# Regrouping of the x loads and output stores by chunk, and later placement of the FFN weight preparation

A Trainium2 kernel in raw Bass, reviewed for correctness before it was run.

## The reference

~~~python
import numpy as np
import jax
import jax.numpy as jnp
def _softmax(x, axis=-1):
    return jax.nn.softmax(x, axis=axis)
def _gelu(x):
    return jax.nn.gelu(x, approximate=True)
def _silu(x):
    return jax.nn.silu(x)
def _sigmoid(x):
    return jax.nn.sigmoid(x)
def _layernorm(x, axis=-1, eps=1e-05):
    m = jnp.mean(x, axis=axis, keepdims=True)
    v = jnp.var(x, axis=axis, keepdims=True)
    return (x - m) / jnp.sqrt(v + eps)
def _scatter_add(tgt, idx, src, axis=0):
    return tgt.at[idx].add(src)
def _segment_sum(src, seg, n):
    return jax.ops.segment_sum(src, seg, n)
kernel_name = 'mk_sandwich_d1_jaxref_r8_a57384'
def setup_inputs(seed: int=0):
    np.random.seed(seed)
    _w = jnp.asarray
    def _L0_attn_setup():
        import jax, jax.numpy as jnp
        import numpy as np
        B, S, D = (8, 256, 128)
        key = jax.random.key(seed)
        k1, k2, k3, k4 = jax.random.split(key, 4)
        x = jax.random.normal(k1, (B, S, D), dtype=jnp.float32)
        W0 = jax.random.normal(k2, (D, D), dtype=jnp.float32) / jnp.sqrt(jnp.float32(D))
        Wkv = jax.random.normal(k3, (2 * D, D), dtype=jnp.float32) / jnp.sqrt(jnp.float32(D))
        bkv = jax.random.normal(k4, (2 * D,), dtype=jnp.float32) * 0.01
        eta = jnp.float32(0.1)
        return {'x': x, 'W0': W0, 'Wkv': Wkv, 'bkv': bkv, 'eta': eta}
    _L0_attn_in = _L0_attn_setup()
    def _L0_ffn_setup():
        import jax, jax.numpy as jnp
        import numpy as np
        DIM = 128
        HIDDEN = 384
        SCALE = 1.0 / 127.0
        def _dequant(w_int, dtype):
            return w_int.astype(dtype) * jnp.asarray(SCALE, dtype)
        key = jax.random.key(seed)
        k_x, k_g, k_u, k_d = jax.random.split(key, 4)
        x = jax.random.normal(k_x, (4, 256, DIM), dtype=jnp.float32)
        w_gate = jax.random.randint(k_g, (HIDDEN, DIM), -127, 128, dtype=jnp.int32)
        w_up = jax.random.randint(k_u, (HIDDEN, DIM), -127, 128, dtype=jnp.int32)
        w_down = jax.random.randint(k_d, (DIM, HIDDEN), -127, 128, dtype=jnp.int32)
        return {'x': x, 'w_gate': w_gate, 'w_up': w_up, 'w_down': w_down}
    _L0_ffn_in = _L0_ffn_setup()
    _d = {'L0_attn_x': _L0_attn_in['x'], 'L0_attn_W0': _L0_attn_in['W0'], 'L0_attn_Wkv': _L0_attn_in['Wkv'], 'L0_attn_bkv': _L0_attn_in['bkv'], 'L0_attn_eta': _L0_attn_in['eta'], 'L0_ffn_w_gate': _L0_ffn_in['w_gate'], 'L0_ffn_w_up': _L0_ffn_in['w_up'], 'L0_ffn_w_down': _L0_ffn_in['w_down']}
    _x0 = _d['L0_attn_x']
    _d['L0_attn_x'] = jax.random.normal(jax.random.fold_in(jax.random.key(seed), 1), (16, 256, 128), dtype=_x0.dtype)
    del _x0
    return _d
def reference(L0_attn_x, L0_attn_W0, L0_attn_Wkv, L0_attn_bkv, L0_attn_eta, L0_ffn_w_gate, L0_ffn_w_up, L0_ffn_w_down):
    def _L0_attn_ref(x, W0, Wkv, bkv, eta):
        import jax, jax.numpy as jnp
        import numpy as np
        B, S, D = (8, 256, 128)
        b, s, d = x.shape
        v = jnp.einsum('bsd,ed->bse', x, Wkv[d:, :]) + bkv[d:]
        scale = 2.0 / (b * d)
        def step(W, inp):
            xt, vt = inp
            y = xt @ W.T
            err = y - vt
            gW = scale * (err.T @ xt)
            return (W - eta * gW, y)
        xs = jnp.swapaxes(x, 0, 1)
        vs = jnp.swapaxes(v, 0, 1)
        _, ys = jax.lax.scan(step, W0, (xs, vs))
        return jnp.swapaxes(ys, 0, 1)
    def _L0_ffn_ref(x, w_gate, w_up, w_down):
        import jax, jax.numpy as jnp
        import numpy as np
        DIM = 128
        HIDDEN = 384
        SCALE = 1.0 / 127.0
        def _dequant(w_int, dtype):
            return w_int.astype(dtype) * jnp.asarray(SCALE, dtype)
        wg = _dequant(w_gate, x.dtype)
        wu = _dequant(w_up, x.dtype)
        wd = _dequant(w_down, x.dtype)
        gate = jnp.einsum('bsd,hd->bsh', x, wg)
        up = jnp.einsum('bsd,hd->bsh', x, wu)
        h = jax.nn.silu(gate) * up
        return jnp.einsum('bsh,dh->bsd', h, wd)
    x = L0_attn_x
    x = x + _layernorm(_L0_attn_ref(_layernorm(x, axis=-1), L0_attn_W0, L0_attn_Wkv, L0_attn_bkv, L0_attn_eta), axis=-1)
    x = x + _layernorm(_L0_ffn_ref(_layernorm(x, axis=-1), L0_ffn_w_gate, L0_ffn_w_up, L0_ffn_w_down), axis=-1)
    return x
_drawn_inputs = setup_inputs
def setup_inputs(seed=0):
    import zlib
    import numpy as np
    out = dict(_drawn_inputs(seed))
    spreads = {}
    factors = {'L0_attn_bkv': 64.0}
    for name, (base, spread) in spreads.items():
        noise = np.random.default_rng([zlib.crc32(name.encode()), seed]).standard_normal(out[name].shape)
        drawn = base * np.exp(spread * noise) if base else spread * noise
        out[name] = jnp.asarray(drawn.astype(out[name].dtype))
    for name, factor in factors.items():
        out[name] = (out[name] * factor).astype(out[name].dtype)
    return out
~~~

## The kernel before

This version passed the check below.

~~~python
from contextlib import ExitStack
import concourse.bass as bass
from concourse import mybir
F32 = mybir.dt.float32
F32R = mybir.dt.float32r
I32 = mybir.dt.int32
ALU = mybir.AluOpType
ACT = mybir.ActivationFunctionType
AX_X = mybir.AxisListType.X
def ttt_swiglu_kernel(nc, x, w0, wkv, bkv, eta, w_gate, w_up, w_down, out):
    BATCH, SEQ, D = x.shape
    HIDDEN = w_gate.shape[0]
    P = 128
    assert D == P and P % BATCH == 0 and HIDDEN % P == 0
    TS = P // BATCH
    CHUNKS = SEQ // TS
    GC = 2
    GROUPS = CHUNKS // GC
    HT = HIDDEN // P
    RING = 3
    assert TS == 8 and HT == 3 and CHUNKS % GC == 0
    EPS = 1e-5
    QSCALE = 1.0 / 127.0
    INV_SQRT_D = float(D) ** -0.5
    NSQ_COLS = P - 2 * BATCH
    MSQ_AT = 2 * BATCH
    HALF = P // 2
    LOADS = [(0, GC), (GC, 4 * GC), (4 * GC, CHUNKS)]
    with ExitStack() as ctx:
        def sb(name, shape, dt=F32):
            return ctx.enter_context(nc.sbuf_tensor(name, shape, dt))
        def psum(name, shape):
            return ctx.enter_context(nc.psum_tensor(name, shape, F32))
        def sem(name):
            return ctx.enter_context(nc.semaphore(name))
        X = sb("X", [P, CHUNKS, D])
        mean_var = sb("mean_var", [P, RING, GC, 2])
        neg_mean = sb("neg_mean", [P, CHUNKS])
        neg_mean_scaled = sb("neg_mean_scaled", [P, CHUNKS])
        rstd1 = sb("rstd1", [P, CHUNKS])
        shift1 = sb("shift1", [P, CHUNKS])
        raw_stats = sb("raw_stats", [P, RING, GC, 6])
        ident = sb("ident", [P, P])
        center = sb("center", [P, P])
        mask_m = sb("mask_m", [P, GC, P])
        mask_n = sb("mask_n", [P, GC, P])
        eps_col = sb("eps_col", [P, GC])
        neg_half = sb("neg_half", [P, GC])
        table_probe = sb("table_probe", [P, GC])
        eta_col = sb("eta_col", [P, 1])
        neg_c = sb("neg_c", [P, 1])
        w0_rows = sb("w0_rows", [P, D])
        wv_rows = sb("wv_rows", [P, D])
        bias = sb("bias", [P, D])
        bias_mean = sb("bias_mean", [P, 1])
        bias_hi = sb("bias_hi", [P, D], F32R)
        bias_lo = sb("bias_lo", [P, D], F32R)
        bias_parts = sb("bias_parts", [P, D], F32R)
        half_ones = sb("half_ones", [P, P], F32R)
        half_ones_f = sb("half_ones_f", [P, P])
        UT = sb("UT", [P, D])
        WvT = sb("WvT", [P, D])
        gate_i = sb("gate_i", [P, HT, D], I32)
        up_i = sb("up_i", [P, HT, D], I32)
        down_i = sb("down_i", [P, HIDDEN], I32)
        gate_f = sb("gate_f", [P, HT, D])
        up_f = sb("up_f", [P, HT, D])
        down_f = sb("down_f", [P, HIDDEN])
        gateT = sb("gateT", [P, HT, P], F32R)
        upT = sb("upT", [P, HT, P], F32R)
        downT = sb("downT", [P, HT, D])
        xn = [sb(f"xn{k}", [P, GC, D]) for k in range(RING)]
        XT = [sb(f"XT{k}", [P, GC, P]) for k in range(RING)]
        TT = [sb(f"TT{k}", [P, GC, P]) for k in range(RING)]
        M = sb("M", [P, GC, P])
        N = sb("N", [P, GC, P])
        Nsq = sb("Nsq", [P, GC, P])
        Qs = sb("Qs", [P, GC, HALF])
        R = sb("R", [P, D])
        E = sb("E", [P, D])
        y = [sb(f"y{k}", [P, GC, D]) for k in range(RING)]
        xn3 = sb("xn3", [P, GC, D])
        x3hi = sb("x3hi", [P, GC * P], F32R)
        x3lo = sb("x3lo", [P, GC * P], F32R)
        silu = [sb(f"silu{t}", [P, GC * P]) for t in range(HT)]
        h = [sb(f"h{t}", [P, GC, P]) for t in range(HT)]
        squares = {i: sb(f"squares{i}", [P, GC, D]) for i in (2, 3, 4)}
        var1 = [sb(f"var1_{k}", [P, GC]) for k in range(RING)]
        meansq = {i: [sb(f"meansq{i}_{k}", [P, GC]) for k in range(RING)] for i in (2, 3, 4)}
        meansq_eps = {i: [sb(f"meansq_eps{i}_{k}", [P, GC]) for k in range(RING)] for i in (2, 3, 4)}
        rstd = {i: [sb(f"rstd{i}_{k}", [P, GC]) for k in range(RING)] for i in (2, 3, 4)}
        ps_tgn = psum("ps_tgn", [P, 4, P])
        ps_pq = psum("ps_pq", [P, 4, P])
        ps_chain = psum("ps_chain", [P, 4, P])
        ps_y = [psum(f"ps_y{j}", [P, 4, P]) for j in range(GC)]
        ps_gate = psum("ps_gate", [P, 4, P])
        ps_up = psum("ps_up", [P, 4, P])
        ps_down = psum("ps_down", [P, 4, P])
        x_loaded = [sem(f"x_loaded{i}") for i in range(len(LOADS))]
        attn_params_loaded = sem("attn_params_loaded")
        ffn_params_loaded = sem("ffn_params_loaded")
        stored = sem("stored")
        consts = sem("consts")
        scaled = sem("scaled")
        setup_psum = sem("setup_psum")
        u_updated = sem("u_updated")
        wv_ready = sem("wv_ready")
        ffn_psum = sem("ffn_psum")
        ffn_float = sem("ffn_float")
        ffn_ready = sem("ffn_ready")
        raw_done, mean_done = sem("raw_done"), sem("mean_done")
        neg_mean_done = sem("neg_mean_done")
        var1_done, rstd1_done, shift1_done = sem("var1_done"), sem("rstd1_done"), sem("shift1_done")
        xn_done = sem("xn_done")
        xt_psum, xt_done = sem("xt_psum"), sem("xt_done")
        gram_psum, m_done, n_done = sem("gram_psum"), sem("m_done"), sem("n_done")
        nsq_psum, nsq_done = sem("nsq_psum"), sem("nsq_done")
        im_done = sem("im_done")
        p_psum, p_added = sem("p_psum"), sem("p_added")
        q_psum, q_done = sem("q_psum"), sem("q_done")
        qq_psum, t_done = sem("qq_psum"), sem("t_done")
        r_psum, r_done = sem("r_psum"), sem("r_done")
        e_psum, e_done = sem("e_psum"), sem("e_done")
        du_psum = sem("du_psum")
        y_psum, y_done = sem("y_psum"), sem("y_done")
        sq_done = {i: sem(f"sq{i}_done") for i in (2, 3, 4)}
        sq_eps_done = {i: sem(f"sq{i}_eps_done") for i in (2, 3, 4)}
        rstd_done = {i: sem(f"rstd{i}_done") for i in (2, 3, 4)}
        x2_done, xn3_done = sem("x2_done"), sem("xn3_done")
        xn3_psum, x3hi_done, x3lo_done = sem("xn3_psum"), sem("x3hi_done"), sem("x3lo_done")
        gate_psum, up_psum = sem("gate_psum"), sem("up_psum")
        silu_done, h_done = sem("silu_done"), sem("h_done")
        down_psum = sem("down_psum")
        out_done = sem("out_done")
        def has(b, off):
            return not isinstance(b, int) or 0 <= b + off < GROUPS
        def at(b, value):
            return isinstance(b, int) and b == value
        def reached(eng, semaphore, value):
            if not isinstance(value, int) or value > 0:
                eng.wait_ge(semaphore, value)
        def run_steps(eng, step, ahead, behind):
            first_full, last_full = behind, GROUPS - 1 - ahead
            rounds = (last_full - first_full + 1) // RING
            for b in range(-ahead, first_full):
                step(b, b % RING)
            with eng.Fori(0, rounds) as i:
                for s in range(RING):
                    step(i * RING + (first_full + s), (first_full + s) % RING)
            for b in range(first_full + RING * rounds, GROUPS + behind):
                step(b, b % RING)
        x_rows = x.rearrange("b (n t) d -> t b n d", t=TS)
        out_rows = out.rearrange("b (n t) d -> t b n d", t=TS)
        block = ctx.enter_context(nc.Block())
        @block.sync
        def _(sp):
            def load_x(i):
                first, end = LOADS[i]
                for t in range(TS):
                    sp.dma_start(X[BATCH * t:BATCH * (t + 1), first:end, :],
                                 x_rows[t, :, first:end, :]).then_inc(x_loaded[i], 16)
            load_x(0)
            sp.dma_start(eta_col[:], eta.partition_broadcast(P)).then_inc(attn_params_loaded, 16)
            sp.dma_start(w0_rows[:], w0).then_inc(attn_params_loaded, 16)
            sp.dma_start(wv_rows[:], wkv[D:2 * D, :]).then_inc(attn_params_loaded, 16)
            sp.dma_start(bias[:], bkv[0, D:2 * D].partition_broadcast(P)).then_inc(attn_params_loaded, 16)
            load_x(1)
            sp.dma_start(gate_i[:], w_gate.rearrange("(t p) d -> p t d", p=P)).then_inc(ffn_params_loaded, 16)
            sp.dma_start(up_i[:], w_up.rearrange("(t p) d -> p t d", p=P)).then_inc(ffn_params_loaded, 16)
            sp.dma_start(down_i[:], w_down).then_inc(ffn_params_loaded, 16)
            load_x(2)
            with sp.Fori(0, GROUPS) as g:
                sp.wait_ge(out_done, g * GC + GC)
                for t in range(TS):
                    sp.dma_start(out_rows[t, :, bass.ds(g * GC, GC), :],
                                 X[BATCH * t:BATCH * (t + 1), bass.ds(g * GC, GC), :]).then_inc(stored, 16)
            sp.wait_ge(stored, 16 * TS * GROUPS)
        @block.gpsimd
        def _(pool):
            g = nc.gpsimd
            g.memset(ident[:], 0.0).then_inc(consts, 1)
            g.memset(mask_m[:], 1.0).then_inc(consts, 1)
            g.memset(mask_n[:], 1.0).then_inc(consts, 1)
            g.memset(eps_col[:], EPS).then_inc(consts, 1)
            g.memset(neg_half[:], -0.5).then_inc(consts, 1)
            g.memset(Nsq[:, :, NSQ_COLS:P], 0.0).then_inc(consts, 1)
            g.memset(half_ones_f[:], 2.0 / P).then_inc(consts, 1)
            pool.wait_ge(consts, 7)
            g.affine_select(out=ident[:], in_=ident[:], compare_op=ALU.not_equal, fill=1.0, base=0,
                            pattern=[[-1, P]], channel_multiplier=1).then_inc(consts, 1)
            v = mask_m[:].rearrange("p c (j i) -> p c j i", i=BATCH)
            g.affine_select(out=v, in_=v, compare_op=ALU.is_gt, fill=0.0, base=0,
                            pattern=[[0, GC], [BATCH, TS], [0, BATCH]], channel_multiplier=-1).then_inc(consts, 1)
            v = mask_n[:].rearrange("p c (j i) -> p c j i", i=BATCH)
            g.affine_select(out=v, in_=v, compare_op=ALU.is_ge, fill=0.0, base=-BATCH,
                            pattern=[[0, GC], [-BATCH, TS], [0, BATCH]], channel_multiplier=1).then_inc(consts, 1)
            def inverse_root(i, c, k):
                pool.wait_ge(sq_done[i], c * GC + GC)
                g.tensor_tensor(meansq_eps[i][k][:], meansq[i][k][:], eps_col[:], ALU.add).then_inc(sq_eps_done[i], 1)
                pool.wait_ge(sq_eps_done[i], c + 1)
                g.tensor_tensor(rstd[i][k][:], meansq_eps[i][k][:], neg_half[:], ALU.pow).then_inc(rstd_done[i], 1)
            def step(b, k):
                k1, k2 = (k - 1) % RING, (k - 2) % RING
                if has(b, -1):
                    inverse_root(2, b - 1, k1)
                if has(b, 3):
                    a = b + 3
                    cols = bass.ds(a * GC, GC)
                    pool.wait_ge(mean_done, a * GC + GC)
                    g.tensor_tensor(var1[k][:], mean_var[:, k, :, 1], eps_col[:], ALU.add).then_inc(var1_done, 1)
                    pool.wait_ge(var1_done, a + 1)
                    g.tensor_tensor(rstd1[:, cols], var1[k][:], neg_half[:], ALU.pow).then_inc(rstd1_done, 1)
                    pool.wait_ge(rstd1_done, a + 1)
                    pool.wait_ge(neg_mean_done, 2 * a + 2)
                    g.tensor_tensor(shift1[:, cols], neg_mean[:, cols], rstd1[:, cols], ALU.mult).then_inc(shift1_done, 1)
                if has(b, -1):
                    inverse_root(3, b - 1, k1)
                if has(b, 2):
                    a = b + 2
                    ident_both = ident[:].unsqueeze(1).to_broadcast([P, GC, P])
                    pool.wait_ge(m_done, a + 1)
                    g.tensor_tensor(TT[k1][:, :, :], M[:], ident_both, ALU.add).then_inc(im_done, 1)
                if has(b, -2):
                    inverse_root(4, b - 2, k2)
            run_steps(pool, step, 3, 2)
        @block.scalar
        def _(act):
            s = nc.scalar
            def square_sum(i, c, j, k, src, shift=0.0):
                s.activation(squares[i][:, j, :], src, ACT.Square, bias=shift, scale=INV_SQRT_D,
                             accum_out=meansq[i][k][:, j:j + 1]).then_inc(sq_done[i], 1)
            def silu_tile(c, t):
                act.wait_ge(gate_psum, c * HT + (t + 1))
                s.activation(silu[t][:], ps_gate[:, 0:GC, :].rearrange("p c r -> p (c r)"), ACT.Silu,
                             scale=QSCALE).then_inc(silu_done, 1)
            def evict_e(b, j):
                act.wait_ge(e_psum, b * GC + (j + 1))
                s.activation(E[:], ps_y[j][:, 0, :], ACT.Identity).then_inc(e_done, 1)
            def evict_y(b, j, k):
                act.wait_ge(y_psum, b * GC + (j + 1))
                s.activation(y[k][:, j, :], ps_y[j][:, 0, :], ACT.Identity).then_inc(y_done, 1)
            def square_y(b, j, k):
                act.wait_ge(y_done, b * GC + (j + 1))
                square_sum(2, b, j, k, y[k][:, j, :])
            def ffn_weights():
                act.wait_ge(ffn_psum, 1)
                s.activation(gateT[:], ps_gate[:, 0:HT, :], ACT.Identity).then_inc(ffn_ready, 1)
                act.wait_ge(ffn_psum, 2)
                s.activation(upT[:], ps_up[:, 0:HT, :], ACT.Identity).then_inc(ffn_ready, 1)
                act.wait_ge(ffn_psum, 3)
                s.activation(downT[:], ps_down[:, 0:HT, :], ACT.Identity).then_inc(ffn_ready, 1)
            def step(b, k):
                k1, k2 = (k - 1) % RING, (k - 2) % RING
                if has(b, 2):
                    a = b + 2
                    act.wait_ge(shift1_done, a + 1)
                    reached(act, du_psum, b * GC)
                    for j in range(GC):
                        n = a * GC + j
                        s.activation(xn[k1][:, j, :], X[:, n, :], ACT.Identity, bias=shift1[:, bass.ds(n, 1)],
                                     scale=rstd1[:, bass.ds(n, 1)]).then_inc(xn_done, 1)
                if has(b, -2):
                    silu_tile(b - 2, 0)
                if has(b, 0):
                    evict_e(b, 0)
                if has(b, -2):
                    silu_tile(b - 2, 1)
                if has(b, 2):
                    act.wait_ge(xt_psum, b + 3)
                    s.activation(XT[k1][:], ps_tgn[:, 0:GC, :], ACT.Identity).then_inc(xt_done, 1)
                if has(b, 0):
                    evict_y(b, 0, k)
                if has(b, -1):
                    for j in range(GC):
                        n = (b - 1) * GC + j
                        act.wait_ge(x2_done, n + 1)
                        square_sum(3, b - 1, j, k1, X[:, n, :], neg_mean_scaled[:, bass.ds(n, 1)])
                if has(b, -2):
                    silu_tile(b - 2, 2)
                if has(b, 1):
                    act.wait_ge(q_psum, b + 2)
                    s.activation(Qs[:], ps_pq[:, 0:GC, 0:HALF], ACT.Identity).then_inc(q_done, 1)
                if has(b, 0):
                    evict_e(b, 1)
                if has(b, 0):
                    square_y(b, 0, k)
                if has(b, -2):
                    act.wait_ge(down_psum, b - 1)
                    for j in range(GC):
                        square_sum(4, b - 2, j, k2, ps_down[:, j, :])
                if has(b, -1):
                    act.wait_ge(xn3_psum, b)
                    s.activation(x3hi[:], ps_gate[:, 0:GC, :].rearrange("p c r -> p (c r)"),
                                 ACT.Identity).then_inc(x3hi_done, 1)
                if has(b, 0):
                    evict_y(b, 1, k)
                if has(b, 0):
                    square_y(b, 1, k)
                if has(b, 2):
                    act.wait_ge(nsq_psum, b + 3)
                    s.activation(Nsq[:, :, 0:NSQ_COLS], ps_tgn[:, 0:GC, 0:NSQ_COLS],
                                 ACT.Identity).then_inc(nsq_done, 1)
                if at(b, -1):
                    ffn_weights()
            act.wait_ge(consts, 7)
            s.activation(table_probe[:], eps_col[:], ACT.Silu)
            run_steps(act, step, 2, 2)
        @block.vector
        def _(dve):
            v = nc.vector
            def setup():
                dve.wait_ge(attn_params_loaded, 4 * 16)
                v.tensor_tensor(w0_rows[:], w0_rows[:], wv_rows[:], ALU.subtract).then_inc(scaled, 1)
                v.tensor_reduce(bias_mean[:], bias[:], AX_X, ALU.add).then_inc(scaled, 1)
                v.tensor_scalar(neg_c[:], eta_col[:], -2.0 / (BATCH * D), None, ALU.mult).then_inc(scaled, 1)
                dve.wait_ge(consts, 10)
                v.tensor_scalar(center[:], ident[:], 1.0 / D, None, ALU.subtract).then_inc(scaled, 1)
                dve.wait_ge(scaled, 3)
                v.tensor_scalar(mask_m[:], mask_m[:], neg_c[:, 0:1], None, ALU.mult).then_inc(scaled, 1)
                v.tensor_scalar(mask_n[:], mask_n[:], neg_c[:, 0:1], None, ALU.mult).then_inc(scaled, 1)
                v.tensor_scalar(bias_mean[:], bias_mean[:], 1.0 / D, None, ALU.mult).then_inc(scaled, 1)
                dve.wait_ge(scaled, 7)
                v.tensor_scalar(bias[:], bias[:], bias_mean[:, 0:1], None, ALU.subtract).then_inc(scaled, 1)
                v.tensor_copy(half_ones[:], half_ones_f[:]).then_inc(scaled, 1)
                dve.wait_ge(scaled, 8)
                v.tensor_copy(bias_hi[:], bias[:]).then_inc(scaled, 1)
                dve.wait_ge(scaled, 10)
                v.tensor_tensor(bias_lo[:], bias[:], bias_hi[:].bitcast(F32), ALU.subtract).then_inc(scaled, 1)
                v.tensor_copy(bias_parts[0:HALF, :], bias_hi[0:HALF, :].bitcast(F32)).then_inc(scaled, 1)
                dve.wait_ge(scaled, 11)
                v.tensor_copy(bias_parts[HALF:P, :], bias_lo[HALF:P, :].bitcast(F32)).then_inc(scaled, 1)
                dve.wait_ge(setup_psum, 1)
                v.tensor_copy(UT[:], ps_y[0][:, 0, :]).then_inc(u_updated, 1)
                dve.wait_ge(setup_psum, 2)
                v.tensor_copy(WvT[:], ps_y[1][:, 0, :]).then_inc(wv_ready, 1)
            def ffn_weights():
                dve.wait_ge(ffn_params_loaded, 3 * 16)
                v.tensor_copy(gate_f[:], gate_i[:]).then_inc(ffn_float, 1)
                v.tensor_copy(up_f[:], up_i[:]).then_inc(ffn_float, 1)
                v.tensor_copy(down_f[:], down_i[:]).then_inc(ffn_float, 1)
            def evict_r(b, j):
                dve.wait_ge(r_psum, b * GC + (j + 1))
                v.tensor_tensor(R[:], ps_chain[:, 0, :], bias[:], ALU.subtract).then_inc(r_done, 1)
            def update_u(b, j):
                dve.wait_ge(du_psum, b * GC + (j + 1))
                v.scalar_tensor_tensor(out=UT[:], in0=ps_chain[:, 1, :], scalar=neg_c[:, 0:1], in1=UT[:],
                                       op0=ALU.mult, op1=ALU.add).then_inc(u_updated, 1)
            def h_tile(c, t):
                dve.wait_ge(up_psum, c * HT + (t + 1))
                dve.wait_ge(silu_done, c * HT + (t + 1))
                v.scalar_tensor_tensor(out=h[t][:], in0=ps_up[:, 0:GC, :], scalar=QSCALE * QSCALE,
                                       in1=silu[t][:].rearrange("p (c r) -> p c r", c=GC),
                                       op0=ALU.mult, op1=ALU.mult).then_inc(h_done, 1)
            def step(b, k):
                k1, k2 = (k - 1) % RING, (k - 2) % RING
                if has(b, 0):
                    evict_r(b, 0)
                if has(b, -3):
                    c = b - 3
                    dve.wait_ge(rstd_done[4], c + 1)
                    for j in range(GC):
                        n = c * GC + j
                        v.scalar_tensor_tensor(out=X[:, n, :], in0=ps_down[:, j, :], scalar=rstd[4][k][:, j:j + 1],
                                               in1=X[:, n, :], op0=ALU.mult, op1=ALU.add).then_inc(out_done, 1)
                if has(b, 3):
                    a = b + 3
                    for i, (first, _) in enumerate(LOADS):
                        if at(a * GC, first):
                            dve.wait_ge(x_loaded[i], 16 * TS)
                    for j in range(GC):
                        v.bn_stats(raw_stats[:, k, j, :], X[:, a * GC + j, :]).then_inc(raw_done, 1)
                if has(b, -2):
                    h_tile(b - 2, 0)
                if has(b, 1):
                    a = b + 1
                    dve.wait_ge(im_done, a + 1)
                    dve.wait_ge(p_psum, a + 1)
                    if has(b, 3):
                        dve.wait_ge(raw_done, (b + 3) * GC + GC)
                    t_cols = TT[(k + 1) % RING][:, :, MSQ_AT:P]
                    v.tensor_tensor(t_cols, ps_pq[:, 0:GC, MSQ_AT:P], t_cols, ALU.add).then_inc(p_added, 1)
                if has(b, 3):
                    if not has(b, 1):
                        dve.wait_ge(raw_done, (b + 3) * GC + GC)
                    for j in range(GC):
                        v.bn_aggr(mean_var[:, k, j, :], raw_stats[:, k, j, :]).then_inc(mean_done, 1)
                if has(b, -1):
                    c = b - 1
                    dve.wait_ge(rstd_done[2], b)
                    dve.wait_ge(y_done, b * GC)
                    for j in range(GC):
                        n = c * GC + j
                        v.scalar_tensor_tensor(out=X[:, n, :], in0=y[k1][:, j, :], scalar=rstd[2][k1][:, j:j + 1],
                                               in1=X[:, n, :], op0=ALU.mult, op1=ALU.add).then_inc(x2_done, 1)
                if has(b, 3):
                    a = b + 3
                    cols = bass.ds(a * GC, GC)
                    dve.wait_ge(mean_done, a * GC + GC)
                    v.tensor_scalar(neg_mean[:, cols], mean_var[:, k, :, 0], -1.0, None,
                                    ALU.mult).then_inc(neg_mean_done, 1)
                    v.tensor_scalar(neg_mean_scaled[:, cols], mean_var[:, k, :, 0], -INV_SQRT_D, None,
                                    ALU.mult).then_inc(neg_mean_done, 1)
                if at(b, -3):
                    setup()
                if has(b, 0):
                    update_u(b, 0)
                if has(b, -2):
                    h_tile(b - 2, 1)
                if has(b, -2):
                    h_tile(b - 2, 2)
                if has(b, 0):
                    evict_r(b, 1)
                if has(b, -1):
                    c = b - 1
                    dve.wait_ge(rstd_done[3], b)
                    dve.wait_ge(x2_done, b * GC)
                    for j in range(GC):
                        n = c * GC + j
                        v.tensor_scalar(xn3[:, j, :], X[:, n, :], neg_mean[:, bass.ds(n, 1)],
                                        rstd[3][k1][:, j:j + 1], ALU.add, ALU.mult).then_inc(xn3_done, 1)
                if has(b, 2):
                    dve.wait_ge(gram_psum, b + 3)
                    v.tensor_tensor(M[:], ps_tgn[:, 0:GC, :], mask_m[:], ALU.mult).then_inc(m_done, 1)
                    v.tensor_tensor(N[:], ps_tgn[:, 0:GC, :], mask_n[:], ALU.mult).then_inc(n_done, 1)
                if has(b, 1):
                    a = b + 1
                    dve.wait_ge(qq_psum, a + 1)
                    dve.wait_ge(p_added, a + 1)
                    quarter = TT[(k + 1) % RING][0:HALF, :, HALF:P]
                    v.tensor_tensor(quarter, ps_pq[0:HALF, 0:GC, HALF:P], quarter, ALU.add).then_inc(t_done, 1)
                if has(b, 0):
                    update_u(b, 1)
                if has(b, -1):
                    dve.wait_ge(xn3_psum, b)
                    dve.wait_ge(x3hi_done, b)
                    v.tensor_tensor(x3lo[:], ps_gate[:, 0:GC, :].rearrange("p c r -> p (c r)"),
                                    x3hi[:].bitcast(F32), ALU.subtract).then_inc(x3lo_done, 1)
                if at(b, -2):
                    ffn_weights()
            run_steps(dve, step, 3, 3)
        @block.tensor
        def _(pe):
            mm = nc.tensor.matmul
            def setup():
                pe.wait_ge(scaled, 4)
                mm(ps_y[0][:, 0, :], w0_rows[:], center[:], start=True, stop=True).then_inc(setup_psum, 1)
                mm(ps_y[1][:, 0, :], wv_rows[:], center[:], start=True, stop=True).then_inc(setup_psum, 1)
            def ffn_weights():
                for i, (src, dst) in enumerate(((gate_f, ps_gate), (up_f, ps_up))):
                    pe.wait_ge(ffn_float, i + 1)
                    for t in range(HT):
                        last = nc.tensor.transpose(dst[:, t, :], src[:, t, :], ident[:])
                    last.then_inc(ffn_psum, 1)
                pe.wait_ge(ffn_float, 3)
                for t in range(HT):
                    last = mm(ps_down[:, t, :], down_f[:, t * P:(t + 1) * P], center[:], start=True, stop=True)
                last.then_inc(ffn_psum, 1)
            def chain_r(b, j, k):
                n = b * GC + j
                pe.wait_ge(u_updated, n + 1)
                pe.wait_ge(xt_done, b + 1)
                mm(ps_chain[:, 0, :], XT[k][:, j, :], UT[:], start=True, stop=True).then_inc(r_psum, 1)
            def chain_e(b, j, k):
                n = b * GC + j
                pe.wait_ge(r_done, n + 1)
                pe.wait_ge(t_done, b + 1)
                if at(n, 0):
                    pe.wait_ge(wv_ready, 1)
                reached(pe, y_done, n - 1)
                mm(ps_y[j][:, 0, :], TT[k][:, j, :], R[:], start=True, stop=False,
                   skip_group_check=True).then_inc(e_psum, 1)
            def chain_u(b, j, k):
                n = b * GC + j
                pe.wait_ge(e_done, n + 1)
                mm(ps_chain[:, 1, :], xn[k][:, j, :], E[:], start=True, stop=True).then_inc(du_psum, 1)
                mm(ps_y[j][:, 0, :], XT[k][:, j, :], WvT[:], start=False, stop=False, skip_group_check=True)
                if at(n, 0):
                    pe.wait_ge(scaled, 13)
                mm(ps_y[j][:, 0, :], half_ones[:], bias_parts[:], start=False, stop=True,
                   skip_group_check=True).then_inc(y_psum, 1)
            def gate_up(c, t):
                if t == 0:
                    pe.wait_ge(x3hi_done, c + 1)
                    pe.wait_ge(x3lo_done, c + 1)
                    if at(c, 0):
                        pe.wait_ge(ffn_ready, 3)
                reached(pe, silu_done, c * HT + t)
                flat = ps_gate[:, 0:GC, :].rearrange("p c r -> p (c r)")
                mm(flat, gateT[:, t, :], x3hi[:], start=True, stop=False)
                mm(flat, gateT[:, t, :], x3lo[:], start=False, stop=True).then_inc(gate_psum, 1)
                reached(pe, h_done, c * HT + t)
                flat = ps_up[:, 0:GC, :].rearrange("p c r -> p (c r)")
                mm(flat, upT[:, t, :], x3hi[:], start=True, stop=False)
                mm(flat, upT[:, t, :], x3lo[:], start=False, stop=True).then_inc(up_psum, 1)
            def down(c, j):
                if j == 0:
                    reached(pe, out_done, c * GC)
                for t in range(HT):
                    pe.wait_ge(h_done, c * HT + (t + 1))
                    last = mm(ps_down[:, j, :], h[t][:, j, :], downT[:, t, :], start=(t == 0), stop=(t == HT - 1))
                if j == GC - 1:
                    last.then_inc(down_psum, 1)
            def step(b, k):
                k1, kn = (k - 1) % RING, (k + 1) % RING
                if has(b, 0):
                    chain_r(b, 0, k)
                if has(b, -2):
                    gate_up(b - 2, 0)
                if has(b, 1):
                    pe.wait_ge(nsq_done, b + 2)
                    pe.wait_ge(im_done, b + 2)
                    reached(pe, t_done, b + 1)
                    for j in range(GC):
                        last = mm(ps_pq[:, j, MSQ_AT:P], Nsq[:, j, :], TT[kn][:, j, MSQ_AT:P], start=True, stop=True)
                    last.then_inc(p_psum, 1)
                if has(b, 0):
                    chain_e(b, 0, k)
                if has(b, -2):
                    gate_up(b - 2, 1)
                if has(b, 2):
                    a = b + 2
                    pe.wait_ge(xn_done, a * GC + GC)
                    reached(pe, nsq_done, b + 2)
                    if at(b, -2):
                        pe.wait_ge(consts, 10)
                    for j in range(GC):
                        last = nc.tensor.transpose(ps_tgn[:, j, :], xn[k1][:, j, :], ident[:])
                    last.then_inc(xt_psum, 1)
                if has(b, 0):
                    chain_u(b, 0, k)
                if has(b, -2):
                    gate_up(b - 2, 2)
                if has(b, 1):
                    pe.wait_ge(p_added, b + 2)
                    for j in range(GC):
                        last = mm(ps_pq[:, j, 0:HALF], Nsq[:, j, :], TT[kn][:, j, HALF:P], start=True, stop=True)
                    last.then_inc(q_psum, 1)
                if has(b, 0):
                    chain_r(b, 1, k)
                if has(b, -2):
                    down(b - 2, 0)
                if has(b, 2):
                    pe.wait_ge(xt_done, b + 3)
                    for j in range(GC):
                        last = mm(ps_tgn[:, j, :], XT[k1][:, j, :], XT[k1][:, j, :], start=True, stop=True)
                    last.then_inc(gram_psum, 1)
                if has(b, 0):
                    chain_e(b, 1, k)
                if has(b, -2):
                    down(b - 2, 1)
                if has(b, 1):
                    pe.wait_ge(q_done, b + 2)
                    for j in range(GC):
                        last = mm(ps_pq[0:HALF, j, HALF:P], Nsq[:, j, 0:HALF], Qs[:, j, :], start=True, stop=True)
                    last.then_inc(qq_psum, 1)
                if has(b, -1):
                    pe.wait_ge(xn3_done, b * GC)
                    reached(pe, silu_done, (b - 1) * HT)
                    if at(b, 1):
                        pe.wait_ge(ffn_ready, 1)
                    for j in range(GC):
                        last = nc.tensor.transpose(ps_gate[:, j, :], xn3[:, j, :], ident[:])
                    last.then_inc(xn3_psum, 1)
                if has(b, 0):
                    chain_u(b, 1, k)
                if has(b, 2):
                    pe.wait_ge(m_done, b + 3)
                    pe.wait_ge(n_done, b + 3)
                    for j in range(GC):
                        last = mm(ps_tgn[:, j, 0:NSQ_COLS], M[:, j, :], N[:, j, 0:NSQ_COLS], start=True, stop=True)
                    last.then_inc(nsq_psum, 1)
                if at(b, -2):
                    ffn_weights()
            setup()
            run_steps(pe, step, 2, 2)
_NAMES = ["L0_attn_x", "L0_attn_W0", "L0_attn_Wkv", "L0_attn_bkv", "L0_attn_eta",
          "L0_ffn_w_gate", "L0_ffn_w_up", "L0_ffn_w_down"]
def kernel(**inputs):
    import numpy as np
    import concourse.bacc as bacc
    from concourse.bass_utils import run_bass_kernel_spmd
    nc = bacc.Bacc("TRN2", target_bir_lowering=False, num_devices=1)
    arrays, args = {}, []
    for name in _NAMES:
        a = np.ascontiguousarray(inputs[name])
        if a.ndim < 2:
            a = a.reshape(1, -1)
        arrays[name + "_dram"] = a
        args.append(nc.dram_tensor(name + "_dram", a.shape, mybir.dt.from_np(a.dtype), kind="ExternalInput").ap())
    shape = inputs["L0_attn_x"].shape
    out = nc.dram_tensor("out_dram", shape, F32, kind="ExternalOutput").ap()
    ttt_swiglu_kernel(nc, *args, out)
    result = run_bass_kernel_spmd(nc, [arrays], core_ids=[0])
    return result.results[0]["out_dram"]
~~~

## The change

The x load and the output store become one 128-partition DMA per chunk, replacing eight 16-partition DMAs per range or group. The early load is split into smaller stages so that the first statistics can start sooner, and each output chunk is stored as soon as it is finished. The FFN weight conversion, transposes and evictions move one or two pipeline steps later, so that they do not delay the start of the attention chain. The arithmetic is meant to stay the same.

~~~diff
--- before.py
+++ after.py
@@ -24,9 +24,9 @@
     INV_SQRT_D = float(D) ** -0.5
     NSQ_COLS = P - 2 * BATCH
     MSQ_AT = 2 * BATCH
     HALF = P // 2
-    LOADS = [(0, GC), (GC, 4 * GC), (4 * GC, CHUNKS)]
+    LOADS = [(0, GC), (GC, 2 * GC), (2 * GC, 4 * GC), (4 * GC, CHUNKS)]
     with ExitStack() as ctx:
         def sb(name, shape, dt=F32):
             return ctx.enter_context(nc.sbuf_tensor(name, shape, dt))
         def psum(name, shape):
@@ -154,12 +154,10 @@
         block = ctx.enter_context(nc.Block())
         @block.sync
         def _(sp):
             def load_x(i):
-                first, end = LOADS[i]
-                for t in range(TS):
-                    sp.dma_start(X[BATCH * t:BATCH * (t + 1), first:end, :],
-                                 x_rows[t, :, first:end, :]).then_inc(x_loaded[i], 16)
+                for n in range(*LOADS[i]):
+                    sp.dma_start(X[:, n, :], x_rows[:, :, n, :]).then_inc(x_loaded[i], 16)
             load_x(0)
             sp.dma_start(eta_col[:], eta.partition_broadcast(P)).then_inc(attn_params_loaded, 16)
             sp.dma_start(w0_rows[:], w0).then_inc(attn_params_loaded, 16)
             sp.dma_start(wv_rows[:], wkv[D:2 * D, :]).then_inc(attn_params_loaded, 16)
@@ -167,15 +165,14 @@
             load_x(1)
             sp.dma_start(gate_i[:], w_gate.rearrange("(t p) d -> p t d", p=P)).then_inc(ffn_params_loaded, 16)
             sp.dma_start(up_i[:], w_up.rearrange("(t p) d -> p t d", p=P)).then_inc(ffn_params_loaded, 16)
             sp.dma_start(down_i[:], w_down).then_inc(ffn_params_loaded, 16)
-            load_x(2)
-            with sp.Fori(0, GROUPS) as g:
-                sp.wait_ge(out_done, g * GC + GC)
-                for t in range(TS):
-                    sp.dma_start(out_rows[t, :, bass.ds(g * GC, GC), :],
-                                 X[BATCH * t:BATCH * (t + 1), bass.ds(g * GC, GC), :]).then_inc(stored, 16)
-            sp.wait_ge(stored, 16 * TS * GROUPS)
+            for i in range(2, len(LOADS)):
+                load_x(i)
+            with sp.Fori(0, CHUNKS) as n:
+                sp.wait_ge(out_done, n + 1)
+                sp.dma_start(out_rows[:, :, n, :], X[:, n, :]).then_inc(stored, 16)
+            sp.wait_ge(stored, 16 * CHUNKS)
         @block.gpsimd
         def _(pool):
             g = nc.gpsimd
             g.memset(ident[:], 0.0).then_inc(consts, 1)
@@ -299,9 +296,9 @@
                 if has(b, 2):
                     act.wait_ge(nsq_psum, b + 3)
                     s.activation(Nsq[:, :, 0:NSQ_COLS], ps_tgn[:, 0:GC, 0:NSQ_COLS],
                                  ACT.Identity).then_inc(nsq_done, 1)
-                if at(b, -1):
+                if at(b, 0):
                     ffn_weights()
             act.wait_ge(consts, 7)
             s.activation(table_probe[:], eps_col[:], ACT.Silu)
             run_steps(act, step, 2, 2)
@@ -365,9 +362,9 @@
                 if has(b, 3):
                     a = b + 3
                     for i, (first, _) in enumerate(LOADS):
                         if at(a * GC, first):
-                            dve.wait_ge(x_loaded[i], 16 * TS)
+                            dve.wait_ge(x_loaded[i], 16 * (LOADS[i][1] - first))
                     for j in range(GC):
                         v.bn_stats(raw_stats[:, k, j, :], X[:, a * GC + j, :]).then_inc(raw_done, 1)
                 if has(b, -2):
                     h_tile(b - 2, 0)
@@ -434,9 +431,9 @@
                     dve.wait_ge(xn3_psum, b)
                     dve.wait_ge(x3hi_done, b)
                     v.tensor_tensor(x3lo[:], ps_gate[:, 0:GC, :].rearrange("p c r -> p (c r)"),
                                     x3hi[:].bitcast(F32), ALU.subtract).then_inc(x3lo_done, 1)
-                if at(b, -2):
+                if at(b, -1):
                     ffn_weights()
             run_steps(dve, step, 3, 3)
         @block.tensor
         def _(pe):
@@ -568,9 +565,9 @@
                     pe.wait_ge(n_done, b + 3)
                     for j in range(GC):
                         last = mm(ps_tgn[:, j, 0:NSQ_COLS], M[:, j, :], N[:, j, 0:NSQ_COLS], start=True, stop=True)
                     last.then_inc(nsq_psum, 1)
-                if at(b, -2):
+                if at(b, 0):
                     ffn_weights()
             setup()
             run_steps(pe, step, 2, 2)
 _NAMES = ["L0_attn_x", "L0_attn_W0", "L0_attn_Wkv", "L0_attn_bkv", "L0_attn_eta",
~~~

## The check

The check is the build for the chip, then a run in the instruction-level simulator with its race detector on. The run must end, and the outputs must be finite and agree with the reference within bounds. The ways it can end:

A. it passes
B. a data race: two accesses to the same memory (SBUF, PSUM or DRAM) that nothing orders, a PSUM bank conflict among them
C. a semaphore race: a wait that different increments can meet, or an increment or clear that is not ordered with a wait and can change what the wait sees
D. deadlock or hang: instructions wait on each other for ever, whether the build finds the cycle, the simulator stops, or the run times out
E. NaN or inf turns up in an output or on the way
F. wrong values: finite, but they differ from the reference by more than the check allows
G. a read of memory that was never written or still holds another tile's data, or an access out of bounds
H. the build refuses the kernel: no space, an operand or instruction that the hardware rules do not allow, or a check of the builder such as low-precision accumulation
I. the chip stops the program with an error

## The review, before the run

The constants are BATCH 16, TS 8, CHUNKS 32, GC 2, GROUPS 16 and RING 3.

**DMA shapes (least trusted).** `sp.dma_start(X[:, n, :], x_rows[:, :, n, :])` pairs a [128, 128] SBUF side with an [8, 16, 128] DRAM side. The `t` stride is 128 and the `b` stride is 32768, so the DRAM side cannot fold to two dimensions.
- Element order agrees. Flat index t*16+b is the partition `BATCH * t + b` that the old slices used.
- The SBUF side keeps its partitions in dim 0 as written. It therefore avoids the later-dim partition step that the Trainium skill's DMA page warns about.
- The same page takes the engine count from the slowest dim of each side separately: 8 and 128 give 8 engines, and the semaphore still reaches 16.
- The builder could demand equal shapes. However, the passing version already loads `eta_col[:]` ([P, 1]) from `eta.partition_broadcast(P)`. `eta` is (1, 1), while `bkv[0, D:2 * D]` gains a leading dim from the same call, so the `eta` source should be [P, 1, 1]. Equal rank is thus probably not required.
- The remaining risk is a stricter check, or a rewrite that splits the SBUF partition dim.

**Load counts.** `LOADS` is (0,2), (2,4), (4,8), (8,32).
- Increments are 32, 32, 64 and 384. The wait `16 * (LOADS[i][1] - first)` gives the same four numbers.
- Each wait takes the full total, so no partial mix of DMAs can meet it.
- The waits fall at a = 0, 1, 2, 4, which is b = -3, -2, -1, 1. The DVE prologue runs b = -3..2 with Python integers, so `at` fires for all four.
- Later X readers are reached through `bn_stats` and the statistics semaphores, as before.

**Stores.** `sp.wait_ge(out_done, n + 1)` follows one DVE increment per chunk, issued in chunk order, 32 in all.
- Chunk n is final at count n+1, and nothing touches it afterwards. The store of chunk n and the DVE write of chunk n+1 use disjoint columns.
- `stored` totals 16*32 = 512, which matches the final wait.
- A runtime index in `X[:, n, :]` is already used by the ACT and DVE loops.
- The DRAM rows of different n are disjoint.

**FFN move, deadlock.** DVE converts at the end of b = -1, PE transposes at the end of b = 0, and ACT evicts at the end of b = 0.
- DVE at b = -1 needs p, gram and qq from PE b = -1 and FFN parameters from DMA. It needs nothing from PE's FFN code.
- PE reaches the end of b = 0 using ACT's `xn_done`, `xt_done`, `e_done` and `q_done` of b = 0. All of these precede ACT's `ffn_weights()`.
- The last ACT item before it waits `nsq_psum` 3, which PE raises before its own `ffn_weights()`.
- PE then waits `ffn_float` 1..3, and ACT waits `ffn_psum` 1..3. There is no cycle.
- SP issues every load without waiting on an engine.
- PE and ACT prologues cover b = -2..1, so `at(b, 0)` is a static match.

**FFN move, banks.** Nothing uses `ps_gate` before the FFN transposes.
- The next write is the xn3 transpose at b = 1, guarded by `pe.wait_ge(ffn_ready, 1)`.
- `ps_up` and `ps_down` are next written at b = 2.
- `if at(c, 0): pe.wait_ge(ffn_ready, 3)` never emits, because b = 2 is already inside PE's Fori and c is not an int. The passing version had the same gap.
- `upT` and `downT` are covered by `x3hi_done` >= 1, raised by ACT in b = 1. That is still after ACT's `ffn_weights()` in b = 0, on an in-order engine. Moving ACT to b = 1 would have broken this; b = 0 does not.

**Other checks.**
- One semaphore is added. SBUF and PSUM allocations are unchanged.
- Every chunk of X is loaded before use: the ranges cover 0..32 without a gap.
- `ident` and `center` are ready long before b = 0 (`consts` 10, `scaled` 4).
- No arithmetic instruction or dtype changed.

Chances: A 82%, B 3%, C 2%, D 2%, E 0.5%, F 2%, G 1.5%, H 6%, I 1%.

Forecast: A

## The result

The version passed the check.

## An earlier try

An earlier version of this change deadlocked:

~~~text
DeadlockException: Deadlock detected!
simulate(): machine quiescent with 29 timeline(s) still parked — deadlock:
  core 0 I-143: parked on SemWait { wait: SyncWait { sync_type: semaphore, id: 116, ant_name: Some("mean_done"), wait_mode: sem_ge_imm, wait_value: Some(10), wait_reg: None }, receive_overhead_ns: 35 }
  core 0 I-145: parked on DeviceAcquire { device: Engine { engine: Pool, component: WAIT_STAGE }, role: OTHER, parts: DeviceParts { mask: 65535, mode: 0 } }
  core 0 I-147: parked on DeviceAcquire { device: Engine { engine: Pool, component: WAIT_STAGE }, role: OTHER, parts: DeviceParts { mask: 65535, mode: 0 } }
  core 0 I-1731: parked on DeviceAcquire { device: Engine { engine: PE, component: WAIT_STAGE }, role: OTHER, parts: DeviceParts { mask: 65535, mode: 0 } }
  core 0 I-1731: parked on SemWait { wait: SyncWait { sync_type: semaphore, id: 131, ant_name: Some("p_added"), wait_mode: sem_ge_imm, wait_value: Some(3), wait_reg: None }, receive_overhead_ns: 29 }
  core 0 I-1732: parked on DeviceAcquire { device: Engine { engine: PE, component: WAIT_STAGE }, role: OTHER, parts: DeviceParts { mask: 65535, mode: 0 } }
[cut]
~~~

From that version to this one:

~~~diff
--- before.py
+++ after.py
@@ -166,7 +166,8 @@
             sp.dma_start(gate_i[:], w_gate.rearrange("(t p) d -> p t d", p=P)).then_inc(ffn_params_loaded, 16)
             sp.dma_start(up_i[:], w_up.rearrange("(t p) d -> p t d", p=P)).then_inc(ffn_params_loaded, 16)
             sp.dma_start(down_i[:], w_down).then_inc(ffn_params_loaded, 16)
-            load_x(2)
+            for i in range(2, len(LOADS)):
+                load_x(i)
             with sp.Fori(0, CHUNKS) as n:
                 sp.wait_ge(out_done, n + 1)
                 sp.dma_start(out_rows[:, :, n, :], X[:, n, :]).then_inc(stored, 16)
~~~

## Which parts matter

Each of these was run through the same check:

- the change without its part at lines 158 to 161 (from `first, end = LOADS[i]`) of the kernel before: failed with a semaphore race ("SemaphoreRace: DVE (I-895) waits for semaphore $100 x_loaded0 >= 32, which can be met by SP (I-52) (incremented it to 16), SP (I-53) (incremented it to 32) and also by SP (I-55) (incremented it to 64), SP (I-56) (incremented it to 80): on hardware the wait may pass after either.")
- the change without its part at lines 171 to 177 (from `load_x(2)`) of the kernel before: deadlocked ("DeadlockException: Deadlock detected! / simulate(): machine quiescent with 29 timeline(s) still parked — deadlock: /   core 0 I-1044: parked on SemWait { wait: SyncWait { sync_type: semaphore, id: 103, ant_name: Some("x_loaded3"), wait_mode: sem_ge_imm, wait_value: Some(384), wait_reg: None }, receive_overhead_ns: 7 }")
- the change without its part at lines 369 to 369 (from `dve.wait_ge(x_loaded[i], 16 * TS)`) of the kernel before: deadlocked ("DeadlockException: Deadlock detected! / simulate(): machine quiescent with 39 timeline(s) still parked — deadlock: /   core 0 I-129: parked on SemWait { wait: SyncWait { sync_type: semaphore, id: 116, ant_name: Some("mean_done"), wait_mode: sem_ge_imm, wait_value: Some(2), wait_reg: None }, receive_overhead_ns: 35 }")

## Why

**Every load stage is issued.** `LOADS` now has four entries, and `for i in range(2, len(LOADS)): load_x(i)` issues stages 2 and 3.

The earlier try had only `load_x(2)` there, so nothing ever raised the fourth load semaphore. Pool stopped on `mean_done` >= 10. From `pool.wait_ge(mean_done, a * GC + GC)`, 10 gives a = 4, hence b = 1.

DVE reaches a = 4 in its own step b = 1, and there the wait on `x_loaded[3]` stands before the `bn_stats` and `bn_aggr` calls that lead to that count. PE's `p_added` >= 3 is also b = 1, and DVE's `p_added` increment stands after the same wait.

DVE's own line is cut from that log. The run with the old `load_x(2)` and store loop put back shows such a line: the machine stops with `x_loaded3` >= 384 parked. Both cases are a missing producer. SP had no further load in its code, and its next wait, on `out_done`, depends on DVE steps after the stuck one.

**The wait matches the increments.** Each load is one DMA per chunk, so the stages raise 32, 32, 64 and 384. `16 * (LOADS[i][1] - first)` asks for exactly those totals.
- With the old constant, 128 is asked of a semaphore that ends at 32. That run deadlocked, with Pool waiting for `mean_done` >= 2, the first group.
- With the old eight-DMA `load_x`, the stage raises 128 and the wait asks for 32. The tool reported a `SemaphoreRace` on `x_loaded0`, because different pairs of DMAs can meet 32.

So the loader, the issue loop and the wait must change together.

**The waits are emitted.** `at(a * GC, first)` needs a Python integer. The stages start at chunks 0, 2, 4 and 8, so a = 0, 1, 2, 4 and b = -3, -2, -1, 1. DVE's first unrolled steps are b = -3 to 2, so all four waits exist. A stage starting at chunk 12 would fall at b = 3, inside `Fori`, and get no wait (not run).

**Stores.** DVE raises `out_done` once per chunk, in chunk order. `sp.wait_ge(out_done, n + 1)` therefore covers the last write of chunk n, and later writes use other columns. `stored` is waited on only at its full total, 16 * 32. Waiting for n would release the store before its chunk (not run).

**FFN preparation.** DVE converts at the end of b = -1; PE and ACT follow at the end of b = 0. The three positions depend on each other; the slips below follow from code order and were not run.
- With PE left at b = -2, PE would wait for `ffn_float` before its b = -1 work. DVE waits in b = -1 for `p_psum` 1, which PE raises in b = -1, and only afterwards converts. That is a cycle.
- With ACT left at b = -1, ACT would wait for `ffn_psum` before its b = 0 work. PE in b = 0 waits for `xn_done` 6, raised by ACT in b = 0, before its own transposes. That is a cycle too.

As written, ACT raises `ffn_ready` before it enters b = 1, and PE's `pe.wait_ge(ffn_ready, 1)` guards the reuse of `ps_gate` in b = 1. `x3hi_done` from ACT's b = 1 covers `upT` for `gate_up` and `downT` for `down` in b = 2.

**DMA shapes.** The element order t*16+b matches the partition order, and the build and the values passed. No run shows how the builder lowers the three-dimensional DRAM side, and none isolates the FFN move or the store form by itself.

## On a chip

The pass says nothing about whether the 128-partition DMAs are faster on a chip: by the Trainium skill's "DMA: Bandwidth & Descriptors", a DRAM side whose slowest dim stays 8 limits each DMA to 8 engines, and nothing shown tells how the access pattern is finally lowered. That the SBUF addresses carry over rests on the code as written: `X[:, n, :]` keeps the partitions in dim 0, as that page requires.

## The review in hindsight

The forecast was right. The deciding step was "Load counts": it set 32, 32, 64 and 384 against the new wait and checked that b = -3, -2, -1 and 1 are unrolled in DVE's prologue. Two of the runs with parts left out failed in just that arithmetic; the third, with the old `load_x(2)` put back, failed because stage 3 was never issued.

Two flaws remain. The line that decided the earlier try, `for i in range(2, len(LOADS))`, is never quoted; the review writes "SP issues every load without waiting on an engine" and "the ranges cover 0..32 without a gap", and the second speaks of the table, not of the calls.

"Moving ACT to b = 1 would have broken this" is placed under buffer coverage. At the end of b = 1 it would be a deadlock: ACT would wait for `xn3_psum` 1 earlier in that step, and PE raises it only after `pe.wait_ge(ffn_ready, 1)`.

The 6% for H came from the DMA shapes. The build accepted them, which does not confirm the argument about `eta`'s rank.

## What to carry to other kernels

When a DMA is cut up differently, recount three things together: the DMAs issued per semaphore, the loop that issues every stage, and the value each consumer waits for. Too high a wait, or a wait for a stage never issued, hangs. A wait below the total that DMAs in flight together on one semaphore raise can be met by the wrong ones, as the Trainium skill's "DMA: Bandwidth & Descriptors" also warns, so wait for their full total.
